# A change to a kernel

A Trainium2 kernel in raw Bass. Each change is traced through the code before it is run; then its result is given, and at the end why.

## The inputs

From the reference program:

~~~python
kernel_name = 'mk_sandwich_d1_jaxref_r8_0cb057'
_drawn_inputs = setup_inputs
def setup_inputs(seed: int=0):
    np.random.seed(seed)
    _w = jnp.asarray
    def _L0_attn_setup():
        import jax, jax.numpy as jnp
        import numpy as np
        import math
        EMB = 256
        HEADS = 16
        HEAD_DIM = EMB // HEADS
        SCALE = math.sqrt(HEAD_DIM)
        def srms_norm(x, eps_min=1e-12):
            d = x.shape[-1]
            xf = x.astype(jnp.float32)
            norm = jnp.linalg.norm(xf * (1.0 / math.sqrt(d)), axis=-1, keepdims=True)
            norm = jnp.maximum(norm, eps_min)
            return (xf / norm).astype(x.dtype)
        key = jax.random.key(seed)
        ks = jax.random.split(key, 6)
        x = jax.random.normal(ks[0], (4, 512, EMB), dtype=jnp.float32)
        std = 1.0 / math.sqrt(EMB)
        Wq = jax.random.normal(ks[1], (EMB, EMB), dtype=jnp.float32) * std
        Wk = jax.random.normal(ks[2], (EMB, EMB), dtype=jnp.float32) * std
        Wv = jax.random.normal(ks[3], (EMB, EMB), dtype=jnp.float32) * std
        Wu = jax.random.normal(ks[4], (EMB, EMB), dtype=jnp.float32) * std
        Wo = jax.random.normal(ks[5], (EMB, EMB), dtype=jnp.float32) * std
        return {'x': x, 'Wq': Wq, 'Wk': Wk, 'Wv': Wv, 'Wu': Wu, 'Wo': Wo}
    _L0_attn_in = _L0_attn_setup()
    def _L0_ffn_setup():
        import jax, jax.numpy as jnp
        import numpy as np
        B, T = (1, 64)
        DIM = 256
        MOE_INTER = 176
        N_EXPERTS = 64
        TOPK = 6
        N_SHARED = 2
        SHARED_INTER = N_SHARED * MOE_INTER
        CAPACITY = 128
        ROUTE_SCALE = 1.0
        key = jax.random.key(seed)
        ks = jax.random.split(key, 8)
        def w(k, shape, fan_in):
            return jax.random.normal(k, shape, jnp.float32) * fan_in ** (-0.5)
        return {'x': jax.random.normal(ks[0], (B, T, DIM), jnp.float32), 'gate_w': w(ks[1], (N_EXPERTS, DIM), DIM), 'w1': w(ks[2], (N_EXPERTS, MOE_INTER, DIM), DIM), 'w2': w(ks[3], (N_EXPERTS, DIM, MOE_INTER), MOE_INTER), 'w3': w(ks[4], (N_EXPERTS, MOE_INTER, DIM), DIM), 'sw1': w(ks[5], (SHARED_INTER, DIM), DIM), 'sw2': w(ks[6], (DIM, SHARED_INTER), SHARED_INTER), 'sw3': w(ks[7], (SHARED_INTER, DIM), DIM)}
    _L0_ffn_in = _L0_ffn_setup()
    _d = {'L0_attn_x': _L0_attn_in['x'], 'L0_attn_Wq': _L0_attn_in['Wq'], 'L0_attn_Wk': _L0_attn_in['Wk'], 'L0_attn_Wv': _L0_attn_in['Wv'], 'L0_attn_Wu': _L0_attn_in['Wu'], 'L0_attn_Wo': _L0_attn_in['Wo'], 'L0_ffn_gate_w': _L0_ffn_in['gate_w'], 'L0_ffn_w1': _L0_ffn_in['w1'], 'L0_ffn_w2': _L0_ffn_in['w2'], 'L0_ffn_w3': _L0_ffn_in['w3'], 'L0_ffn_sw1': _L0_ffn_in['sw1'], 'L0_ffn_sw2': _L0_ffn_in['sw2'], 'L0_ffn_sw3': _L0_ffn_in['sw3']}
    _x0 = _d['L0_attn_x']
    _d['L0_attn_x'] = jax.random.normal(jax.random.fold_in(jax.random.key(seed), 1), (8, 512, 256), dtype=_x0.dtype)
    del _x0
    return _d
def setup_inputs(seed=0):
    import zlib
    import numpy as np
    out = dict(_drawn_inputs(seed))
    spreads = {}
    factors = {}
    for name, (base, spread) in spreads.items():
        noise = np.random.default_rng([zlib.crc32(name.encode()), seed]).standard_normal(out[name].shape)
        drawn = base * np.exp(spread * noise) if base else spread * noise
        out[name] = jnp.asarray(drawn.astype(out[name].dtype))
    for name, factor in factors.items():
        out[name] = (out[name] * factor).astype(out[name].dtype)
    return out
~~~

## The kernel

This version passes the check below. Parts that the changes do not touch are left out, as marked.

~~~python
from contextlib import ExitStack
import concourse.bass as bass
import numpy as np
from concourse import mybir
F32, F32R, F16, BF16 = mybir.dt.float32, mybir.dt.float32r, mybir.dt.float16, mybir.dt.bfloat16
I32, U32 = mybir.dt.int32, mybir.dt.uint32
ALU, ACT, AX = mybir.AluOpType, mybir.ActivationFunctionType, mybir.AxisListType
P = 128
B, L, D = 8, 512, 256
T = L // P
K = D // P
N = B * L
H, DH = 16, 16
E, F, CAP, TOPK = 64, 176, 128, 6
FS = 2 * F
FH = F // 2
FW = 96
EPS, EPS_NORM = 1e-5, 1e-12
ROW = D + E
CHUNKS = [(0, 128), (128, 128), (256, 96)]
CHOICE = 4096
J = T * TOPK
ACC_ROWS = 1 + N + P
WB = 8
AHEAD = 4
NS = 2
YS = 4
XS = 8
SOON, HSTEPS, RANKS = 6, 30, 3
RING = WB * (K * 2 * F + 2 * D)
WORK = RING + XS * ROW + 2 * K * P + 2 * 2 * P
def build(nc, x, wq, wk, wv, wu, wo, gate_w, w13, w2, sw13, sw2, out):
    ctx = ExitStack()
    with ctx:
        def sb(name, shape, dt=F32):
            return ctx.enter_context(nc.sbuf_tensor(name, shape, dt))
        def sem(name):
            return ctx.enter_context(nc.semaphore(name))
        rows = nc.dram_tensor("token_rows", (1 + N, ROW), F32, kind="Internal").ap()
        sums = [nc.dram_tensor(f"sums{j}", (ACC_ROWS, D), F32, kind="Internal").ap() for j in range(2)]
        resid = sb("resid", [P, B, T, D])
        WCOLS = 5 * D
# ... lines 43 to 45 left out
        gate_hi, gate_lo = sb("gate_hi", [P, K, E], F32R), sb("gate_lo", [P, K, E], F32R)
# ... lines 47 to 54 left out
        before = sb("before", [P, P], BF16)
# ... lines 56 to 74 left out
        with ExitStack() as attention:
            def attention_sb(name, shape, dt):
                return attention.enter_context(nc.sbuf_tensor(name, shape, dt))
# ... lines 78 to 81 left out
        class Carve:
            def __init__(self, tensor):
                self.tensor, self.at = tensor, 0
            def take(self, *shape):
                n = int(np.prod(shape))
                view = self.tensor[:, self.at:self.at + n]
                self.at += n
                names = "abcd"[:len(shape)]
                if len(shape) > 1:
                    view = view.rearrange(f"p ({' '.join(names)}) -> p {' '.join(names)}",
                                          **dict(zip(names[1:], shape[1:])))
                return view
        s = Carve(small)
        stats1, mv1, ve1, nm1, r1, shift1 = s.take(T, 6), s.take(T, 2), s.take(T), s.take(T), s.take(T), s.take(T)
        stats2, mv2, ve2, nm2, r2, shift2 = s.take(T, 6), s.take(T, 2), s.take(T), s.take(T), s.take(T), s.take(T)
        stats3, mv3, ve3, nm3, r3, shift3 = s.take(T, 6), s.take(T, 2), s.take(T), s.take(T), s.take(T), s.take(T)
        statsc, mvc, vec, nmc, rc, shiftc = s.take(T, 6), s.take(T, 2), s.take(2, T), s.take(2, T), s.take(2, T), s.take(2, T)
        power, norm = s.take(T * H), s.take(T * H)
        root_work = s.take(T * H)
        top, expsum, expinv, top8 = s.take(T), s.take(T), s.take(T), s.take(T, 8)
        padded = s.take(T, E + 2)
        taken_now = s.take(E)
        code = s.take(E)
        a = Carve(work)
        k_sb, v_sb, xn, u_sb = (a.take(T, D) for _ in range(4))
        q_sb = a.take(K, L)
        kv_sb = a.take(K, P)
        raw_at = a.at
        o_sb, sq, on, un, y_sb = (a.take(T, D) for _ in range(5))
        logit, keys = (a.take(T, E) for _ in range(2))
        xg = a.take(T, ROW)
        gate_cols, gate, replaced = a.take(L), a.take(K, E), a.take(T, E + 2)
        assert a.at <= WORK
        r = Carve(work)
        r.at = raw_at
# ... lines 117 to 133 left out
        CT = T // 2
        CN, SOONER = B * T // CT, 4
        HALVES = T // CT
        GROUPS = [[HALVES * b + h for h in range(HALVES)] for b in range(B - 1)] + [[CN - HALVES + h] for h in range(HALVES)]
# ... lines 138 to 142 left out
        def s0(n):
            here = s0_first.shape[1]
            if n < here:
                return s0_first[:, n]
            return (tu, hT)[(n - here) // 3][:, (n - here) % 3, :].rearrange("p (t d) -> p t d", d=D)
        def half_batch(tensor, n):
            return tensor.rearrange("(p t) d -> p t d", t=T)[:, n % HALVES * CT:(n % HALVES + 1) * CT]
        def tiles_at(n):
            return slice(n % HALVES * CT, (n % HALVES + 1) * CT)
        bank = [ctx.enter_context(nc.psum_tensor(f"bank{j}", [P, 512], F32)) for j in range(8)]
# ... lines 153 to 165 left out
        S = {n: sem(n) for n in names}
# ... lines 167 to 172 left out
        def wait_apart(engine, *waits):
            engine.wait_ge(S["pool_const"], 1)
            for n, v in waits:
                engine.wait_ge(S[n], v)
        def tile_of(t):
            return slice(t * P, (t + 1) * P)
        def half(ap, c_):
            return ap[:, 2 * c_:2 * c_ + 2, :].rearrange("p t d -> p (t d)")
        def token_rows_of(tensor, b, width):
            first = 1 + b * L
            return tensor[first:first + L, 0:width].rearrange("(p t) d -> p t d", t=T)
        def valid(b):
            return 0 <= b < B
        def in_loop(b):
            return 0 <= b < SOON
        def iterations(body):
            for i in range(-2, B + 7):
                body(i)
        def x2T_parts(b):
            if b == B - 2:
                return xT_hi, xT_lo
            return x2T_hi[:, b % RANKS], x2T_lo[:, b % RANKS]
        def up_banks(j):
            return ((4, 5), (6, 7), (4, 5))[j]
        def late_bank(b, n):
            return 5 + (8 * (b - SOON) + n) % 3
        def expert_steps(engine, step, after=2):
            for e in range(E + after):
                step(e)
        def late_step(e, b):
            return e - 2 - HSTEPS * (b - SOON)
        block = ctx.enter_context(nc.Block())
        @block.sync
        def _(sp):
# ... lines 207 to 209 left out
            sp.dma_start(resid[:, 1], x[1].rearrange("(p t) d -> p t d", t=T)).then_inc(dma_x[1], 16)
            sp.dma_start(gate[:, :, :], gate_w).then_inc(S["dma_wg"], 16)
            sp.dma_start(raw_13, sw13).then_inc(S["dma_w13"], 16)
            sp.dma_start(raw_2[:, 0:2, :], sw2[0:2 * P].rearrange("(c p) n -> p c n", p=P)).then_inc(S["dma_w2"], 16)
# ... lines 214 to 216 left out
            sp.wait_ge(S["pool_const"], 1)
            sp.dma_start(rows[0:1, :].rearrange("o (a b) -> o a b", a=2), zeros[0:1, :].rearrange("p (o d) -> p o d", o=1).to_broadcast([1, 2, D])[:, :, 0:ROW // 2]).then_inc(S["dma_zero_rows"], 16)
            sp.dma_start(sums[0][1 + SOON * L:ACC_ROWS, :].rearrange("(p r) d -> p r d", p=P),
                         zeros.rearrange("p (o d) -> p o d", o=1).to_broadcast([P, (N + P - SOON * L) // P, D])).then_inc(S["dma_zero0"], 16)
            sp.dma_start(sums[1][1:ACC_ROWS, :].rearrange("(p r) d -> p r d", p=P),
                         zeros.rearrange("p (o d) -> p o d", o=1).to_broadcast([P, (N + P) // P, D])).then_inc(S["dma_zero1"], 16)
            def load_expert(e):
                slot = e % WB
                sp.dma_start(w13_sb[slot], w13[:, e]).then_inc(dma_w13[slot], 16)
                sp.dma_start(w2_sb[slot][0:FW], w2[:, e]).then_inc(dma_w2[slot], 16)
            def rows_out(b):
                sp.wait_ge(S["act_xn2"], b + 1)
                sp.wait_ge(S["act_scores"], b + 1)
                sp.dma_start(token_rows_of(rows, b, ROW), xg).then_inc(S["dma_rows"], 16)
            def shared_rows_out(b):
                sp.wait_ge(S["act_z"], 2 * b + 2)
                sp.dma_start(token_rows_of(sums[0], b, D), z_sb).then_inc(S["dma_z"], 16)
# ... lines 234 to 261 left out
            def load_sum(j, n):
                sp.dma_start(s1[:, n] if j else s0(n), half_batch(sums[j][1 + n // HALVES * L:1 + (n // HALVES + 1) * L, :], n)).then_inc(dma_s[n], 16)
# ... lines 264 to 280 left out
        def _(pool):
# ... lines 282 to 304 left out
            def norm_factors(r, shift, ve, nm, ready, root, done, value, used=None, uses=1):
                if used is not None and value > 1:
                    pool.wait_ge(S[used], uses * (value - 1))
                pool.wait_ge(S[ready], value)
                pool.tensor_tensor(r, ve, neg_half[:, 0:ve.shape[1]], ALU.pow).then_inc(S[root], 1)
                pool.wait_ge(S[root], value)
                pool.tensor_tensor(shift, nm, r, ALU.mult).then_inc(S[done], 1)
            def row_factors(b):
                norm_factors(r1, shift1, ve1, nm1, "dve_mv1", "pool_root1", "pool_r1", b + 1, "act_xn")
                if b == 0:
                    counters()
            def output_factors(b):
                norm_factors(r2, shift2, ve2, nm2, "dve_mv2", "pool_root2", "pool_r2", b + 1, "act_yn", 2)
            def residual_factors(b):
                norm_factors(r3, shift3, ve3, nm3, "dve_mv3", "pool_root3", "pool_r3", b + 1, "act_xn2")
            def gates(b):
                pool.wait_ge(S["act_u"], 2 * b + 2)
                pool.wait_ge(S["dve_norm"], b + 1)
                if b > 0:
                    pool.wait_ge(S["dve_on"], b)
                pool.tensor_tensor(un.rearrange("p t (h d) -> p (t h) d", d=DH), u_sb.rearrange("p t (h d) -> p (t h) d", d=DH),
                                   norm.rearrange("p (n o) -> p n o", o=1).to_broadcast([P, T * H, DH]), ALU.mult).then_inc(S["pool_un"], 1)
            def residual(b, h):
                pool.wait_ge(S["act_yn"], 2 * b + h + 1)
                two = slice(2 * h, 2 * h + 2)
                pool.tensor_tensor(resid[:, b, two], resid[:, b, two], y_sb[:, two], ALU.add).then_inc(S["pool_x1"], 1)
            def hidden_lo(b, j):
                w = CHUNKS[j][1]
                if b > 0:
                    pool.wait_ge(S["pe_down"], 2 * b)
                pool.wait_ge(S["act_hT"], 3 * b + j + 1)
                pool.tensor_tensor(hT_lo[0:w, j, :], hT[0:w, j, :], hT_hi[0:w, j, :].bitcast(F32), ALU.subtract).then_inc(S["pool_hT"], 1)
            def counters():
                pool.iota(iota_pos[:, :], pattern=[[1, P]], base=0, channel_multiplier=0, allow_small_or_imprecise_dtypes=True)
                pool.iota(iota_e[:, :], pattern=[[1, E]], base=1, channel_multiplier=0, allow_small_or_imprecise_dtypes=True)
                pool.iota(expert_base[:, :, :], pattern=[[0, T], [CHOICE, E]], base=CHOICE, channel_multiplier=0, allow_small_or_imprecise_dtypes=True)
                pool.iota(token_code[:, :, :], pattern=[[L, B], [1, T]], base=-N // 2, channel_multiplier=T, allow_small_or_imprecise_dtypes=True)
                pool.iota(slot_dump[:, :], pattern=[[0, 1]], base=1 + N, channel_multiplier=1, allow_small_or_imprecise_dtypes=True).then_inc(S["pool_const2"], 1)
# ... lines 343 to 362 left out
            def gather(e):
                if e >= XS:
                    pool.wait_ge(S["act_ye"], e - XS + 1)
                pool.indirect_dma_start(out=xe[:, e % XS, :], out_offset=None, in_=rows,
                                        in_offset=bass.IndirectOffsetOnAxis(ap=gather_rows[:, e:e + 1], axis=0)).then_inc(dma_xe[e % XS], 16)
            def scatter(e):
                j = (e + 1) % NS
                if e >= NS:
                    pool.wait_ge(S[f"dma_scatter{j}"], 16 * (e // NS))
                pool.wait_ge(S["act_ye"], e + 1)
                pool.indirect_dma_start(out=sums[j], out_offset=bass.IndirectOffsetOnAxis(ap=scatter_rows[:, e:e + 1], axis=0),
                                        in_=ye[:, e % YS, :], in_offset=None, compute_op=ALU.add).then_inc(S[f"dma_scatter{j}"], 16)
            for e in range(AHEAD):
                gather(e)
            def experts(e):
                if e + AHEAD < E:
                    gather(e + AHEAD)
                if e == 2:
                    pool.wait_ge(S["dma_zero1"], 16)
                if e == 3:
                    pool.wait_ge(S["dma_zero0"], 16)
                    pool.wait_ge(S["dma_z"], 16 * SOON)
                if e >= 2:
                    scatter(e - 2)
            expert_steps(pool, experts)
            def factors(m):
                r_, pieces = m % 2, GROUPS[m]
                tiles = slice(tiles_at(pieces[0]).start, tiles_at(pieces[-1]).stop)
                if m >= 2:
                    pool.wait_ge(S["act_cn"], GROUPS[m - 2][-1] + 1)
                norm_factors(rc[:, r_, tiles], shiftc[:, r_, tiles], vec[:, r_, tiles], nmc[:, r_, tiles], "dve_mvc", "pool_rootc", "pool_rc", m + 1)
            def result_rows(n):
                pool.wait_ge(S["act_cn"], n + 1)
                rows_ = resid[:, n // HALVES, n % HALVES * CT]
                pool.tensor_tensor(rows_, rows_, s0(n)[:, 0], ALU.add).then_inc(S["pool_fin"], 1)
            factors(0)
            for m, pieces in enumerate(GROUPS):
# ... lines 400 to 405 left out
        def _(act):
            def hi_part(out_, in_, done):
                nc.scalar.activation(out_, in_, ACT.Copy).then_inc(S[done], 1)
            def weights_hi(n):
                act.wait_ge(dma_w[n], 16)
                hi_part(w_hi[:, :, n * D:(n + 1) * D], raw_w[:, :, n * D:(n + 1) * D], "act_w")
            def normed(out_, rows_, r, shift, done):
                for t in range(len(rows_)):
                    last = nc.scalar.activation(out_[:, t, 0:D], rows_[t], ACT.Identity, bias=shift[:, t:t + 1], scale=r[:, t:t + 1])
                last.then_inc(S[done], 1)
            def tiles_of(x_):
                return [x_[:, t, :] for t in range(x_.shape[1])]
            def norm_rows(b):
                if b == 0:
                    for n in range(3):
                        weights_hi(n)
                act.wait_ge(S["pool_r1"], b + 1)
                if b > 0:
                    act.wait_ge(S["pe_trx"], 2 * b)
                normed(xn, tiles_of(resid[:, b]), r1, shift1, "act_xn")
            def rows_hi(b, c_):
                if b == 0 and c_ == 0:
                    weights_hi(3)
                if b > 0:
                    act.wait_ge(S["pe_u"], 2 * b)
                    act.wait_ge(S["pe_q"], 2 * b)
                act.wait_ge(S["pe_trx"], 2 * b + c_ + 1)
                hi_part(xT_hi[:, c_, :], bank[2 + c_][:, :], "act_xT")
                if b == 0 and c_ == K - 1:
                    late_weights()
            def late_weights():
                weights_hi(4)
                act.wait_ge(S["dma_w13"], 16)
                hi_part(s13_hi[:, :, :], raw_13, "act_w")
                act.wait_ge(S["dma_w2"], 32)
                hi_part(s2_hi[:, 0:2, :], raw_2[:, 0:2, :], "act_w")
                hi_part(s2_hi[0:FS - 2 * P, 2, :], raw_2[0:FS - 2 * P, 2, :], "act_w")
                act.wait_ge(S["dma_wg"], 16)
                hi_part(gate_hi[:, :, :], gate[:, :, :], "act_w")
            def queries(b, c_):
                act.wait_ge(S["pe_q"], 2 * b + c_ + 1)
                if b > 0:
                    act.wait_ge(S["pe_out"], 2 * b)
                nc.scalar.activation(q_sb[:, c_, :], bank[2 + c_][:, :], ACT.Relu, scale=0.25).then_inc(S["act_q"], 1)
            def keys_values(b, t):
                act.wait_ge(S["pe_kvp"], 4 * b + t + 1)
                if b > 0:
                    act.wait_ge(S["pe_kv"], b)
                nc.scalar.activation(k_sb[:, t, :], bank[t % 2][:, 0:D], ACT.Relu, scale=0.25)
                nc.scalar.activation(v_sb[:, t, :], bank[t % 2][:, D:2 * D], ACT.Copy).then_inc(S["act_kv"], 1)
            def gates(b, h):
                act.wait_ge(S["pe_u"], 2 * b + h + 1)
                if b > 0:
                    act.wait_ge(S["pool_un"], b)
                nc.scalar.activation(half(u_sb, h), bank[h][:, :], ACT.Silu).then_inc(S["act_u"], 1)
            def squares(b, h):
                act.wait_ge(S["pe_out"], 2 * b + h + 1)
                if b == 0:
                    act.wait_ge(S["dve_w"], 8)
                else:
                    act.wait_ge(S["dve_power"], b)
                nc.scalar.activation(half(sq, h), bank[h][:, :], ACT.Square).then_inc(S["act_sq"], 1)
            def outputs(b, h):
                act.wait_ge(S["pe_out"], 2 * b + h + 1)
                if b == 0:
                    act.wait_ge(S["dve_w"], 8)
                else:
                    act.wait_ge(S["dve_on"], b)
                nc.scalar.activation(half(o_sb, h), bank[h][:, :], ACT.Copy).then_inc(S["act_o"], 1)
            def output_hi(b, c_):
                act.wait_ge(S["pe_tro"], 2 * b + c_ + 1)
                if b > 0:
                    act.wait_ge(S["pe_wo"], 2 * b)
                hi_part(oT_hi[:, c_, :], bank[c_][:, :], "act_oT")
            def output_rows(b, h):
                act.wait_ge(S["pool_r2"], b + 1)
                if b > 0:
                    act.wait_ge(S["pool_x1"], 2 * b)
                two = slice(2 * h, 2 * h + 2)
                normed(y_sb[:, two], [bank[6 + h][:, t * D:(t + 1) * D] for t in range(2)], r2[:, two], shift2[:, two], "act_yn")
            def rows_for_experts(b):
                act.wait_ge(S["pool_r3"], b + 1)
                if b > 0:
                    act.wait_ge(S["dma_rows"], 16 * b)
                    act.wait_ge(S["pe_trx2"], 2 * b)
                normed(xg, tiles_of(resid[:, b]), r3, shift3, "act_xn2")
            def gate_rows_hi(b, c_):
                act.wait_ge(S["pe_trx2"], 2 * b + c_ + 1)
                if b == B - 2:
                    act.wait_ge(S["pe_u"], 2 * B)
                    act.wait_ge(S["pe_q"], 2 * B)
                elif b >= RANKS:
                    act.wait_ge(S["pe_up"], 6 * (b - RANKS + 1))
                hi_part(x2T_parts(b)[0][:, c_, :], bank[4 + c_][:, :], "act_x2h")
            def gate_columns(b):
                act.wait_ge(S["pe_gp"], b + 1)
                if b > 0:
                    act.wait_ge(S["pe_gate"], b)
                nc.scalar.activation(gate_cols[0:E, :], bank[3][0:E, :], ACT.Copy).then_inc(S["act_gl"], 1)
            def exponential(b):
                act.wait_ge(S["dve_logit"], b + 1)
                nc.scalar.activation(logit, logit, ACT.Exp).then_inc(S["act_exp"], 1)
            def scores(b):
                act.wait_ge(S["dve_padded"], b + 1)
                nc.scalar.activation(xg[:, :, D:ROW], padded[:, :, 0:E], ACT.Copy).then_inc(S["act_scores"], 1)
            def h_silu(b, j):
                w = CHUNKS[j][1]
                act.wait_ge(S["pe_up"], 6 * b + 2 * j + 1)
                if b > 0:
                    act.wait_ge(S["dve_h"], 3 * (b - 1) + j + 1)
                bank_ = up_banks(j)[0] if in_loop(b) else late_bank(b, 2 * j)
                nc.scalar.activation(tu[0:w, j, :], bank[bank_][0:w, :], ACT.Silu).then_inc(S["act_tu"], 1)
            def h_hidden_hi(b, j):
                w = CHUNKS[j][1]
                act.wait_ge(S["dve_h"], 3 * b + j + 1)
                if b > 0:
                    act.wait_ge(S["pe_down"], 2 * b)
                hi_part(hT_hi[0:w, j, :], hT[0:w, j, :], "act_hT")
            def h_out(b, h):
                act.wait_ge(S["pe_down"], 2 * b + h + 1)
                if in_loop(b):
                    if b > 0:
                        act.wait_ge(S["dma_z"], 16 * b)
                    else:
                        for n in ("dma_zero_rows", "dma_zero0", "dma_zero1"):
                            act.wait_ge(S[n], 16)
                    to, bank_ = z_sb, 4 + h
                else:
                    to, bank_ = z_late[:, b - SOON], late_bank(b, 6 + h)
                nc.scalar.activation(half(to, h), bank[bank_][:, :], ACT.Copy).then_inc(S["act_z"], 1)
            def body(i):
                if valid(i - 5):
# ... lines 538 to 592 left out
            def xeT_copy(e):
                act.wait_ge(S["pe_xeT"], e + 1)
                if e >= 2:
                    act.wait_ge(S["pe_eup"], e - 1)
                nc.scalar.activation(xeT[:, e % 2].rearrange("p k s -> p (k s)"), bank[0][:, 0:D], ACT.Copy).then_inc(S["act_xeT"], 1)
            def silu(e):
                act.wait_ge(S["pe_eup"], e + 1)
                if e >= 2:
                    act.wait_ge(S["dve_hid"], e - 1)
                nc.scalar.activation(silu_a[:, e % 2], bank[2 + e % 2][:, 0:F], ACT.Silu).then_inc(S["act_silu"], 1)
            def hidT_copy(e):
                act.wait_ge(S["pe_hidT"], e + 1)
                if e >= 2:
                    act.wait_ge(S["pe_edown"], e - 1)
                nc.scalar.activation(hidT[0:FH, e % 2].rearrange("p c s -> p (c s)"), bank[1][0:FH, 0:2 * P], ACT.Copy).then_inc(S["act_hidT"], 1)
            def weigh(e):
                act.wait_ge(S["pe_edown"], e + 1)
                if e >= YS:
                    act.wait_ge(S[f"dma_scatter{(e + 1) % NS}"], 16 * ((e - YS) // NS + 1))
                nc.scalar.activation(ye[:, e % YS], bank[4][:, 0:D], ACT.Copy, scale=xe[:, e % XS, D + e:D + e + 1]).then_inc(S["act_ye"], 1)
            act.wait_ge(S["dve_index"], 1)
            xeT_copy(0)
# ... lines 615 to 639 left out
        def _(dve):
            links = {"n": 0}
            def link(ins):
                ins.then_inc(S["dve_link"], 1)
                links["n"] += 1
                dve.wait_ge(S["dve_link"], links["n"])
            def link_apart(ins):
                ins.then_inc(S["dve_link"], 1)
                links["n"] += 1
                wait_apart(dve, ("dve_link", links["n"]))
            def lo_part(out_, in_, hi, sem_name):
                nc.vector.tensor_tensor(out_, in_, hi.bitcast(F32), ALU.subtract).then_inc(S[sem_name], 1)
            def norm_stats(rows_, stats, mv, ve, nm, mv_done, *ready):
                wait_apart(dve, *ready)
                for t in range(len(rows_)):
                    last = nc.vector.bn_stats(stats[:, t, :], rows_[t])
                link_apart(last)
                for t in range(len(rows_)):
                    last = nc.vector.bn_aggr(mv[:, t, :], stats[:, t, :])
                link(last)
                nc.vector.tensor_scalar(ve, mv[:, :, 1], EPS, None, ALU.add)
                nc.vector.tensor_scalar(nm, mv[:, :, 0], -1.0, None, ALU.mult).then_inc(S[mv_done], 1)
            def row_stats(b):
                dve.wait_ge(dma_x[b], 16)
                norm_stats([resid[:, b, t, :] for t in range(T)], stats1, mv1, ve1, nm1, "dve_mv1", *([("pool_r1", b)] if b > 0 else []))
            def weights_lo(n):
                dve.wait_ge(S["act_w"], n + 1)
                lo_part(w_lo[:, :, n * D:(n + 1) * D], raw_w[:, :, n * D:(n + 1) * D], w_hi[:, :, n * D:(n + 1) * D], "dve_w")
            def late_weights():
                weights_lo(4)
                dve.wait_ge(S["act_w"], 8)
                lo_part(s13_lo[:, :, :], raw_13, s13_hi[:, :, :], "dve_w")
                lo_part(s2_lo[:, 0:2, :], raw_2[:, 0:2, :], s2_hi[:, 0:2, :], "dve_w")
                lo_part(s2_lo[0:FS - 2 * P, 2, :], raw_2[0:FS - 2 * P, 2, :], s2_hi[0:FS - 2 * P, 2, :], "dve_w")
                dve.wait_ge(S["act_w"], 9)
                lo_part(gate_lo[:, :, :], gate[:, :, :], gate_hi[:, :, :], "dve_w")
            def rows_lo(b, c_):
                if b == 0 and c_ == 0:
                    for n in range(4):
                        weights_lo(n)
                dve.wait_ge(S["act_xT"], 2 * b + c_ + 1)
                lo_part(xT_lo[:, c_, :], bank[2 + c_][:, :], xT_hi[:, c_, :], "dve_xT")
            def token_codes():
                dve.wait_ge(S["pool_const2"], 2)
                nc.vector.scalar_tensor_tensor(token_code[:, :, :].rearrange("p b t -> p (b t)"), token_code[:, :, :].rearrange("p b t -> p (b t)"), 0.0,
                                               token_code[:, :, :].rearrange("p b t -> p (b t)"), ALU.is_ge, ALU.add).then_inc(S["dve_const"], 1)
                dve.wait_ge(S["dve_const"], 1)
                nc.vector.tensor_copy(token_code2[:, :, :, :].rearrange("p b t q -> p (b t) q"), token_code[:, :, :].rearrange("p b (t o) -> p (b t) o", o=1).to_broadcast([P, B * T, 2]))
            def own_blocks(b):
                if b > 0:
                    dve.wait_ge(S["pe_out"], 2 * b)
                else:
                    dve.wait_ge(S["pool_const2"], 1)
                dve.wait_ge(S["pe_kv"], b + 1)
                nc.vector.tensor_tensor(kv_sb, bank[3][:, 0:K * P].rearrange("p (k n) -> p k n", k=K),
                                        block_mask[:, :].rearrange("p (o n) -> p o n", o=1).to_broadcast([P, K, P]), ALU.mult).then_inc(S["dve_kv"], 1)
                if b == 0:
                    late_weights()
                    token_codes()
            def head_power(b):
                dve.wait_ge(S["act_sq"], 2 * b + 2)
                link(nc.vector.tensor_reduce(power, sq.rearrange("p t (h d) -> p (t h) d", d=DH), AX.X, ALU.add))
                nc.vector.tensor_scalar(power, power, 1.0 / DH, EPS_NORM ** 2, ALU.mult, ALU.max).then_inc(S["dve_power"], 1)
            def head_root(b):
                dve.wait_ge(S["dve_power"], b + 1)
# ... lines 705 to 716 left out
            def output(b):
                dve.wait_ge(S["pool_un"], b + 1)
                dve.wait_ge(S["act_o"], 2 * b + 2)
                if b > 0:
                    dve.wait_ge(S["pe_tro"], 2 * b)
                nc.vector.tensor_tensor(on, o_sb, un, ALU.mult).then_inc(S["dve_on"], 1)
            def output_lo(b, c_):
                dve.wait_ge(S["act_oT"], 2 * b + c_ + 1)
                lo_part(oT_lo[:, c_, :], bank[c_][:, :], oT_hi[:, c_, :], "dve_oT")
            def output_stats(b):
                y = [bank[6 + t // 2][:, (t % 2) * D:(t % 2 + 1) * D] for t in range(T)]
                norm_stats(y, stats2, mv2, ve2, nm2, "dve_mv2", ("pe_wo", 2 * b + 2), *([("pool_r2", b)] if b > 0 else []))
            def residual_stats(b):
                norm_stats([resid[:, b, t, :] for t in range(T)], stats3, mv3, ve3, nm3, "dve_mv3", ("pool_x1", 2 * b + 2), *([("pool_r3", b)] if b > 0 else []))
            def gate_rows_lo(b, c_):
                dve.wait_ge(S["act_x2h"], 2 * b + c_ + 1)
                hi, lo = x2T_parts(b)
                lo_part(lo[:, c_, :], bank[4 + c_][:, :], hi[:, c_, :], "dve_x2l")
            def highest(b):
                dve.wait_ge(S["pe_gate"], b + 1)
                lg = bank[2][:, 0:T * E].rearrange("p (t e) -> p t e", t=T)
                link(nc.vector.tensor_reduce(top, lg, AX.X, ALU.max))
                nc.vector.tensor_tensor(logit, lg, top.rearrange("p (t o) -> p t o", o=1).to_broadcast([P, T, E]), ALU.subtract).then_inc(S["dve_logit"], 1)
            def softmax(b):
                dve.wait_ge(S["act_exp"], b + 1)
                link(nc.vector.tensor_reduce(expsum, logit, AX.X, ALU.add))
                link(nc.vector.reciprocal(expinv, expsum))
                if b > 0:
                    dve.wait_ge(S["act_scores"], b)
                nc.vector.tensor_tensor(padded[:, :, 0:E], logit, expinv.rearrange("p (t o) -> p t o", o=1).to_broadcast([P, T, E]), ALU.mult).then_inc(S["dve_padded"], 1)
            def choose(b):
                wait_apart(dve, ("dve_padded", b + 1))
                for t in range(T):
                    last = nc.vector.max(top8[:, t, :], padded[:, t, :])
                link_apart(last)
                for t in range(T):
                    last = nc.vector.match_replace(replaced[:, t, :], top8[:, t, :], padded[:, t, :], -1.0)
                link(last)
                if b > 0:
                    dve.wait_ge(S["pe_pos"], b)
                nc.vector.tensor_scalar(sel[:, :, :], replaced[:, :, 0:E], 0.0, None, ALU.is_lt).then_inc(S["dve_sel"], 1)
            def slot_keys(b):
                dve.wait_ge(S["pe_pos"], b + 1)
                nc.vector.tensor_tensor(keys, bank[2][:, 0:T * E].rearrange("p (t e) -> p t e", t=T), sel[:, :, :], ALU.mult).then_inc(S["dve_keys"], 1)
            def chosen_before(b):
                if b == B - 1:
                    return
                dve.wait_ge(S["pe_pos"], b + 1)
                link(nc.vector.tensor_reduce(taken_now, sel[:, :, :].rearrange("p t e -> p e t"), AX.X, ALU.add))
                nc.vector.tensor_tensor(taken[:, :], taken[:, :], taken_now, ALU.add).then_inc(S["dve_taken"], 1)
            def choices(b):
                wait_apart(dve, ("dve_keys", b + 1))
                for t in range(T):
                    last = nc.vector.max(key8[:, t, :], keys[:, t, :])
                link_apart(last)
                link(nc.vector.tensor_copy(key_i[:, :].rearrange("p (t j) -> p t j", t=T), key8[:, :, 0:TOPK]))
                nc.vector.tensor_scalar(pos_i[:, :], key_i[:, :], CHOICE - 1, None, ALU.bitwise_and)
                link(nc.vector.tensor_scalar(e_i[:, :], key_i[:, :], CHOICE.bit_length() - 1, None, ALU.logical_shift_right))
                nc.vector.tensor_copy(pos_h[:, :, :], pos_i[:, :].rearrange("p (j o) -> p j o", o=1).to_broadcast([P, J, 2]))
                link(nc.vector.tensor_copy(e_h[:, :, :], e_i[:, :].rearrange("p (j o) -> p j o", o=1).to_broadcast([P, J, 2])))
            def matches(out_, numbers, counted):
                n = counted.shape[1] // 2
                return nc.vector.tensor_tensor(out_.rearrange("p j (n q) -> p j n q", q=2),
                                               numbers.rearrange("p j (o q) -> p j o q", o=1).to_broadcast([P, J, n, 2]),
                                               counted.rearrange("p (o n q) -> p o n q", o=1, q=2).to_broadcast([P, J, n, 2]), ALU.is_equal)
            def onehot_expert(b):
                if b > 0:
                    dve.wait_ge(S["pe_table"], b)
                matches(onehot_e[:, :, :], e_h[:, :, :], iota_e[:, :]).then_inc(S["dve_expert"], 1)
            def onehot_slot(b):
                if b > 0:
                    dve.wait_ge(S["pe_table"], b)
                matches(onehot_pos[:, :, :], pos_h[:, :, :], iota_pos[:, :]).then_inc(S["dve_onehot"], 1)
            def codes(b):
                dve.wait_ge(S["dve_expert"], b + 1)
                by_tile = onehot_e[:, :, :].rearrange("p (t j) (n q) -> p t (j n) q", t=T, q=2)
                code_b = token_code2[:, b].rearrange("p t (o q) -> p t o q", o=1).to_broadcast([P, T, TOPK * E // 2, 2])
                nc.vector.tensor_tensor(by_tile, by_tile, code_b, ALU.mult).then_inc(S["dve_onehot"], 1)
            def add_table(b):
                dve.wait_ge(S["pe_table"], b + 1)
                nc.vector.tensor_tensor(table[:, :], table[:, :], bank[6][:, 0:E], ALU.add).then_inc(S["dve_table"], 1)
            def index():
                dve.wait_ge(S["dve_table"], B)
                cd = table[:, :]
                neg, used = logit[:, 0, :], logit[:, 1, :]
                nc.vector.tensor_scalar(neg, cd, 0.0, float(N // 2), ALU.is_lt, ALU.add)
                link(nc.vector.tensor_scalar(used, cd, 0.0, None, ALU.not_equal))
                link(nc.vector.tensor_tensor(code, cd, neg, ALU.add))
                link(nc.vector.tensor_tensor(code, code, used, ALU.mult))
                link(nc.vector.tensor_scalar(used, used, -1.0, 1.0, ALU.mult, ALU.add))
                nc.vector.tensor_copy(gather_rows[:, :], code)
                nc.vector.scalar_tensor_tensor(scatter_rows[:, :], used, slot_dump[:, 0:1], code, ALU.mult, ALU.add).then_inc(S["dve_index"], 1)
            def h_hidden(b, j):
                w = CHUNKS[j][1]
                dve.wait_ge(S["act_tu"], 3 * b + j + 1)
                dve.wait_ge(S["pe_up"], 6 * b + 2 * j + 2)
                if b > 0:
                    dve.wait_ge(S["act_hT"], 3 * (b - 1) + j + 1)
                    if b <= SOON:
                        dve.wait_ge(S["pool_hT"], 3 * (b - 1) + j + 1)
                    else:
                        dve.wait_ge(S["dve_hT"], 3 * (b - 1 - SOON) + j + 1)
                bank_ = up_banks(j)[1] if in_loop(b) else late_bank(b, 2 * j + 1)
                nc.vector.tensor_tensor(hT[0:w, j, :], tu[0:w, j, :], bank[bank_][0:w, :], ALU.mult).then_inc(S["dve_h"], 1)
            def h_hidden_lo(b, j):
                w = CHUNKS[j][1]
                dve.wait_ge(S["pe_down"], 2 * b)
                dve.wait_ge(S["act_hT"], 3 * b + j + 1)
                lo_part(hT_lo[0:w, j, :], hT[0:w, j, :], hT_hi[0:w, j, :], "dve_hT")
# ... lines 826 to 875 left out
            def hidden_rows(e):
                dve.wait_ge(S["act_silu"], e + 1)
                if e >= 2:
                    dve.wait_ge(S["pe_hidT"], e - 1)
                nc.vector.tensor_tensor(hid[:, e % 2], silu_a[:, e % 2], bank[2 + e % 2][:, F:2 * F], ALU.mult).then_inc(S["dve_hid"], 1)
            def experts(e):
                if e < E:
                    hidden_rows(e)
                for b in range(SOON, B):
                    at_ = late_step(e, b)
                    for j in range(3):
                        if at_ == 8 * j + 8:
                            h_hidden(b, j)
                        if at_ == 8 * j + 10:
                            h_hidden_lo(b, j)
            expert_steps(dve, experts)
            LAG = 4
            for n in range(CN + LAG):
                if n < CN:
# ... lines 895 to 897 left out
                    if b >= SOON:
                        add.then_inc(S["dve_const"], 1)
                        dve.wait_ge(S["dve_const"], 2 + n - SOON * HALVES)
                        dve.wait_ge(S["act_z"], 2 * b + 2)
                        add = nc.vector.tensor_tensor(s0(n)[:, 1], s0(n)[:, 1], z_late[:, b - SOON, n % HALVES * CT + 1], ALU.add)
                    add.then_inc(S["dve_total"], 1)
                if 1 <= n <= CN and n - 1 == GROUPS[group_of[n - 1]][-1]:
                    m = group_of[n - 1]
# ... lines 906 to 913 left out
                    nc.vector.tensor_scalar(vec[:, r_, tiles], mvc[:, tiles, 1], EPS, None, ALU.add)
                    nc.vector.tensor_scalar(nmc[:, r_, tiles], mvc[:, tiles, 0], -1.0, None, ALU.mult).then_inc(S["dve_mvc"], 1)
                if n < CN:
                    dve.wait_ge(S["pe_total"], n + 1)
# ... lines 918 to 920 left out
                if n >= LAG:
                    m_ = n - LAG
                    dve.wait_ge(S["act_cn"], m_ + 1)
                    rows_ = resid[:, m_ // HALVES, m_ % HALVES * CT + 1]
                    nc.vector.tensor_tensor(rows_, rows_, s0(m_)[:, 1], ALU.add).then_inc(S["dve_fin"], 1)
        @block.tensor
        def _(pe):
            ALL = slice(None)
            def product(out_, pairs, start=True, stop=True):
                for n, ((ah, al), (bh, bl)) in enumerate(pairs):
                    first, last_ = start and n == 0, stop and n == len(pairs) - 1
                    nc.tensor.matmul(out_, ah, bh, start=first, stop=False)
                    nc.tensor.matmul(out_, ah, bl, start=False, stop=False)
                    last = nc.tensor.matmul(out_, al, bh, start=False, stop=last_)
                return last
            def transposes(src, c_, bank_, done):
                for t in range(T):
                    last = nc.tensor.transpose(bank[bank_][:, tile_of(t)], src[:, t, c_ * P:(c_ + 1) * P], ident[:, :])
                last.then_inc(S[done], 1)
            def parts(hi, lo, *index):
                return hi[index], lo[index]
# ... lines 942 to 951 left out
                if c_ == 1:
                    if 1 <= b <= 3:
                        pe.wait_ge(S["dve_kv"], b)
                    elif b >= 4:
                        pe.wait_ge(S["act_gl"], b - 3)
                transposes(xn, c_, 2 + c_, "pe_trx")
            def rows_ready(b):
                pe.wait_ge(S["act_xT"], 2 * b + 2)
                pe.wait_ge(S["dve_xT"], 2 * b + 2)
            def queries(b, c_):
                rows_ready(b)
                if b == 0 and c_ == 0:
                    pe.wait_ge(S["dve_w"], 1)
                if c_ == 0:
                    if b >= 4:
                        pe.wait_ge(S["dve_logit"], b - 3)
                    else:
                        pe.wait_ge(S["dve_xT"], 2 * b + 1)
                if c_ == 1:
                    pe.wait_ge(S["dve_xT"], 2 * b + 2)
                last = product(bank[2 + c_][:, :], [(parts(w_hi, w_lo, ALL, k, slice(c_ * P, (c_ + 1) * P)), parts(xT_hi, xT_lo, ALL, k, ALL)) for k in range(K)])
                last.then_inc(S["pe_q"], 1)
            def keys_values(b, t):
                if t == 0:
                    rows_ready(b)
                if b == 0 and t == 0:
                    pe.wait_ge(S["dve_w"], 3)
                if t == 0:
                    if b >= 1:
                        pe.wait_ge(S["act_sq"], 2 * b - 1)
                if t == 1:
# ... lines 983 to 990 left out
            def gates(b, h):
                if h == 0:
                    rows_ready(b)
                if b == 0 and h == 0:
                    pe.wait_ge(S["dve_w"], 4)
                if h == 0:
                    pe.wait_ge(S["act_kv"], 4 * b + 3)
# ... lines 998 to 1003 left out
            def blocks_kv(b):
                pe.wait_ge(S["act_kv"], 4 * b + 4)
                pe.wait_ge(S["act_q"], 2 * b + 2)
                for c_ in range(K):
                    for t in range(T):
                        last = nc.tensor.matmul(bank[3][:, c_ * P:(c_ + 1) * P], k_sb[:, t, c_ * P:(c_ + 1) * P], v_sb[:, t, c_ * P:(c_ + 1) * P],
                                                start=(t == 0), stop=(t == T - 1))
                last.then_inc(S["pe_kv"], 1)
# ... lines 1012 to 1042 left out
            def output_product(b, h):
                pe.wait_ge(S["act_oT"], 2 * b + 2)
                pe.wait_ge(S["dve_oT"], 2 * b + 2)
                if b == 0 and h == 0:
                    pe.wait_ge(S["dve_w"], 5)
                if h == 0:
                    if 1 <= b <= 2:
# ... lines 1050 to 1078 left out
            def gate_product(b):
                pe.wait_ge(S["act_x2h"], 2 * b + 2)
                pe.wait_ge(S["dve_x2l"], 2 * b + 2)
                if b == 0:
                    pe.wait_ge(S["dve_w"], 9)
                if b >= 5:
                    pe.wait_ge(S["act_gl"], b)
                else:
                    pe.wait_ge(S["dve_kv"], b + 4)
                hi, lo = x2T_parts(b)
                last = product(bank[3][0:E, :], [(parts(gate_hi, gate_lo, ALL, k, ALL), parts(hi, lo, ALL, k, ALL)) for k in range(K)])
                last.then_inc(S["pe_gp"], 1)
            def logits(b):
                pe.wait_ge(S["act_gl"], b + 1)
                if b >= 4:
                    pe.wait_ge(S["dve_keys"], b)
                else:
                    pe.wait_ge(S["dve_xT"], 2 * b + 9)
                for t in range(T):
                    last = nc.tensor.transpose(bank[2][:, t * E:(t + 1) * E], gate_cols[0:E, tile_of(t)], ident[0:E, 0:E])
                last.then_inc(S["pe_gate"], 1)
            def positions(b):
                pe.wait_ge(S["dve_sel"], b + 1)
                if b == 0:
                    pe.wait_ge(S["pool_const2"], 2)
                else:
                    pe.wait_ge(S["dve_taken"], b)
                if b >= 4:
                    pe.wait_ge(S["dve_logit"], b + 1)
                else:
                    pe.wait_ge(S["act_q"], 2 * b + 9)
                every = bank[2][:, 0:T * E].rearrange("p (t e) -> p t e", t=T)
                def to_tiles(rows_, first):
                    return rows_.rearrange("p (o e) -> p o e", o=1).to_broadcast([P, T - first, E])
                nc.tensor.matmul(every, ones[0:1, :], expert_base[:, :, :], start=True, stop=False)
                nc.tensor.matmul(every, ones[:, :], to_tiles(taken[:, :], 0), start=False, stop=False)
                for t in range(T):
                    nc.tensor.matmul(every, before[:, :], to_tiles(sel[:, t, :], 0), start=False, stop=False)
                for t in range(T - 1):
                    last = nc.tensor.matmul(every[:, t + 1:T], same[:, :], to_tiles(sel[:, t, :], t + 1), start=False, stop=t == T - 2)
                last.then_inc(S["pe_pos"], 1)
            def queue_table(b):
                pe.wait_ge(S["dve_onehot"], 2 * b + 2)
                if b == 0:
                    pe.wait_ge(S["act_yn"], 2 * b + 5)
                elif b == 7:
                    pe.wait_ge(S["dve_table"], b)
                else:
                    pe.wait_ge(S["act_tu"], 3 * b - 1)
                for j in range(J):
                    last = nc.tensor.matmul(bank[6][:, 0:E], onehot_pos[:, j, :], onehot_e[:, j, :], start=(j == 0), stop=(j == J - 1))
                last.then_inc(S["pe_table"], 1)
# ... lines 1131 to 1169 left out
            def h_up(b, j, part, ks=range(K)):
                o, w = CHUNKS[j]
                if 0 in ks:
                    if in_loop(b):
                        if j == 0 and part == 0:
                            pe.wait_ge(S["dve_x2l"], 2 * b + 2)
                            if b == 0:
                                pe.wait_ge(S["dve_w"], 8)
                        h_free(b, j, part)
                    else:
# ... lines 1180 to 1187 left out
            def h_down_tile(b, t, bank_):
                last = product(bank[bank_][:, (t % 2) * D:(t % 2 + 1) * D],
                               [((hT_hi[0:w, j, tile_of(t)], hT_lo[0:w, j, tile_of(t)]), (s2_hi[0:w, j, :], s2_lo[0:w, j, :]))
                                for j, (_, w) in enumerate(CHUNKS)])
                if t % 2:
                    last.then_inc(S["pe_down"], 1)
# ... lines 1194 to 1208 left out
            def late_down(b, t):
                if t == 0:
                    pe.wait_ge(S["act_hT"], 3 * b + 3)
                    pe.wait_ge(S["dve_hT"], 3 * (b - SOON) + 3)
                if t % 2 == 0:
                    late_free(b, 6 + t // 2)
                h_down_tile(b, t, late_bank(b, 6 + t // 2))
# ... lines 1216 to 1270 left out
            def tokens_T(e):
                pe.wait_ge(dma_xe[e % XS], 16 * (e // XS + 1))
                if e >= 1:
                    pe.wait_ge(S["act_xeT"], e)
                for c_ in range(K):
                    last = nc.tensor.transpose(bank[0][:, c_ * P:(c_ + 1) * P], xe[:, e % XS, c_ * P:(c_ + 1) * P], ident[:, :])
                last.then_inc(S["pe_xeT"], 1)
            def expert_up(e):
                slot = e % WB
                pe.wait_ge(dma_w13[slot], 16 * (e // WB + 1))
                pe.wait_ge(S["act_xeT"], e + 1)
                if e >= 2:
                    pe.wait_ge(S["dve_hid"], e - 1)
                for c_ in range(K):
                    last = nc.tensor.matmul(bank[2 + e % 2][:, 0:2 * F], xeT[:, e % 2, c_, :], w13_sb[slot][:, c_, :], start=(c_ == 0), stop=(c_ == K - 1))
                last.then_inc(S["pe_eup"], 1)
            def hidden_T(e):
                pe.wait_ge(S["dve_hid"], e + 1)
                if e >= 1:
                    pe.wait_ge(S["act_hidT"], e)
                for c_ in range(2):
                    last = nc.tensor.transpose(bank[1][0:FH, c_ * P:(c_ + 1) * P], hid[:, e % 2, c_ * FH:(c_ + 1) * FH], ident[:, :])
                last.then_inc(S["pe_hidT"], 1)
            def expert_down(e):
                slot = e % WB
                pe.wait_ge(dma_w2[slot], 16 * (e // WB + 1))
                pe.wait_ge(S["act_hidT"], e + 1)
                if e >= 1:
                    pe.wait_ge(S["act_ye"], e)
                else:
                    pe.wait_ge(S["act_z"], 2 * SOON)
                for c_ in range(2):
                    last = nc.tensor.matmul(bank[4][:, 0:D], hidT[0:FH, e % 2, c_, :], w2_sb[slot][0:FH, c_, :], start=(c_ == 0), stop=(c_ == 1))
                last.then_inc(S["pe_edown"], 1)
# ... lines 1305 to 1334 left out
def kernel(L0_attn_x, L0_attn_Wq, L0_attn_Wk, L0_attn_Wv, L0_attn_Wu, L0_attn_Wo, L0_ffn_gate_w, L0_ffn_w1, L0_ffn_w2,
# ... lines 1336 to 1338 left out
    def features_first(w):
        return np.asarray(w).T.reshape(K, P, -1).transpose(1, 0, 2)
    w1, w2, w3 = (np.asarray(w) for w in (L0_ffn_w1, L0_ffn_w2, L0_ffn_w3))
    both = np.concatenate([w1, w3], axis=1)
# ... lines 1343 to 1353 left out
    aps = [nc.dram_tensor(n, a.shape, mybir.dt.from_np(a.dtype), kind="ExternalInput").ap() for n, a in arrays.items()]
    result = nc.dram_tensor("result", (B, L, D), F32, kind="ExternalOutput").ap()
# ... lines 1356 to 1359 left out
~~~

## The check

Each version is built for the chip and then run in the instruction-level simulator with its race detector on. The run must end, and the outputs must be finite and agree with the reference within bounds. A version can fail by a data race, a semaphore race, a deadlock, NaN or inf, wrong values, a read of memory that it has not written, or a refusal by the build. The simulator fills memory that was never written with NaN and refuses most reads of bytes that still belong to an earlier tile.

## Change 1, to the kernel above

~~~diff
--- before.py
+++ after.py
@@ -98,7 +98,7 @@
         statsc, mvc, vec, nmc, rc, shiftc = s.take(T, 6), s.take(T, 2), s.take(2, T), s.take(2, T), s.take(2, T), s.take(2, T)
         power, norm = s.take(T * H), s.take(T * H)
         root_work = s.take(T * H)
-        top, expsum, expinv, top8 = s.take(T), s.take(T), s.take(T), s.take(T, 8)
+        lowest, expsum, expinv, top8 = s.take(T), s.take(T), s.take(T), s.take(T, 8)
         padded = s.take(T, E + 2)
         taken_now = s.take(E)
         code = s.take(E)
@@ -441,7 +441,7 @@
                 hi_part(s2_hi[:, 0:2, :], raw_2[:, 0:2, :], "act_w")
                 hi_part(s2_hi[0:FS - 2 * P, 2, :], raw_2[0:FS - 2 * P, 2, :], "act_w")
                 act.wait_ge(S["dma_wg"], 16)
-                hi_part(gate_hi[:, :, :], gate[:, :, :], "act_w")
+                nc.scalar.activation(gate_hi[:, :, :], gate[:, :, :], ACT.Copy, scale=-1.0).then_inc(S["act_w"], 1)
             def queries(b, c_):
                 act.wait_ge(S["pe_q"], 2 * b + c_ + 1)
                 if b > 0:
@@ -504,7 +504,11 @@
                 nc.scalar.activation(gate_cols[0:E, :], bank[3][0:E, :], ACT.Copy).then_inc(S["act_gl"], 1)
             def exponential(b):
                 act.wait_ge(S["dve_logit"], b + 1)
-                nc.scalar.activation(logit, logit, ACT.Exp).then_inc(S["act_exp"], 1)
+                if b > 0:
+                    act.wait_ge(S["dve_padded"], b)
+                for t in range(T):
+                    last = nc.scalar.activation(logit[:, t, :], bank[2][:, t * E:(t + 1) * E], ACT.Exp, bias=lowest[:, t:t + 1], scale=-1.0, accum_out=expsum[:, t:t + 1])
+                last.then_inc(S["act_exp"], 1)
             def scores(b):
                 act.wait_ge(S["dve_padded"], b + 1)
                 nc.scalar.activation(xg[:, :, D:ROW], padded[:, :, 0:E], ACT.Copy).then_inc(S["act_scores"], 1)
@@ -672,7 +676,7 @@
                 lo_part(s2_lo[:, 0:2, :], raw_2[:, 0:2, :], s2_hi[:, 0:2, :], "dve_w")
                 lo_part(s2_lo[0:FS - 2 * P, 2, :], raw_2[0:FS - 2 * P, 2, :], s2_hi[0:FS - 2 * P, 2, :], "dve_w")
                 dve.wait_ge(S["act_w"], 9)
-                lo_part(gate_lo[:, :, :], gate[:, :, :], gate_hi[:, :, :], "dve_w")
+                nc.vector.scalar_tensor_tensor(gate_lo[:, :, :], gate[:, :, :], -1.0, gate_hi[:, :, :].bitcast(F32), ALU.mult, ALU.subtract).then_inc(S["dve_w"], 1)
             def rows_lo(b, c_):
                 if b == 0 and c_ == 0:
                     for n in range(4):
@@ -735,11 +739,11 @@
             def highest(b):
                 dve.wait_ge(S["pe_gate"], b + 1)
                 lg = bank[2][:, 0:T * E].rearrange("p (t e) -> p t e", t=T)
-                link(nc.vector.tensor_reduce(top, lg, AX.X, ALU.max))
-                nc.vector.tensor_tensor(logit, lg, top.rearrange("p (t o) -> p t o", o=1).to_broadcast([P, T, E]), ALU.subtract).then_inc(S["dve_logit"], 1)
+                if b > 0:
+                    dve.wait_ge(S["act_exp"], b)
+                nc.vector.tensor_reduce(lowest, lg, AX.X, ALU.min).then_inc(S["dve_logit"], 1)
             def softmax(b):
                 dve.wait_ge(S["act_exp"], b + 1)
-                link(nc.vector.tensor_reduce(expsum, logit, AX.X, ALU.add))
                 link(nc.vector.reciprocal(expinv, expsum))
                 if b > 0:
                     dve.wait_ge(S["act_scores"], b)
~~~

### Trace

1. The diff, hunk by hunk.
- Small carve: `top` becomes `lowest`, same `s.take(T)`, same offset.
- ACT `late_weights`: `gate_hi` is written with `scale=-1.0`, still one increment of `act_w`.
- ACT `exponential(b)`: new wait on `dve_padded` at b for b > 0. Four activations read `bank[2]` and `lowest`, and write `logit` and `expsum`. The last increments `act_exp`.
- DVE `late_weights`: `gate_lo` comes from a `scalar_tensor_tensor`, one increment of `dve_w`.
- DVE `highest(b)`: the subtraction and one link go. A wait on `act_exp` at b is added, and a min reduction of bank 2 increments `dve_logit`.
- DVE `softmax(b)`: the sum reduction and its link go.

2. Is the sign arithmetic right? `gate_hi` is the rounded -g, and `gate_lo` is g * -1 - gate_hi, the remainder of -g. The product in bank 3 is therefore the negated logits, and the copy and transposes carry it unchanged into bank 2. The minimum of -l is -max(l). The activation computes exp(-1 * (-l) + lowest) = exp(l - max). Values agree with the old formula.

3. Are the increments kept? `act_w` still reaches 9 after the gate, and `dve.wait_ge(S["act_w"], 9)` precedes the read of `gate_hi`. `dve_w` still counts 9 at the gate, matching `pe.wait_ge(S["dve_w"], 9)`. `links["n"]` counts itself, so two dropped links disturb no value.

4. Operand legality. ScalarE may read fp32 PSUM. The bias `lowest[:, t:t + 1]` is a [P, 1] operand, and the scale is an immediate. The output `logit[:, t, :]` has 64 elements, as does `bank[2][:, t * E:(t + 1) * E]`. The accumulator output sums along the free dimension, giving one column of `expsum` per tile. The DVE operation has two SBUF tensors, both starting at partition 0.

5. Is `expsum` or `logit` overwritten too early? `exponential(1)` waits `dve_padded` >= 1, which comes after the reciprocal and multiplication of softmax(0). At b = 7 it waits for 7, after softmax(6). For the first write, b = 0, neither buffer has an earlier user printed in this chain. `softmax(b)` reads both after `act_exp` b + 1, attached to the fourth activation; ScalarE is strict FIFO. These edges hold.

6. Is `lowest` overwritten while ACT reads it? `highest(b)` waits `act_exp` >= b, and exponential(b - 1) is then complete. Its reader waits `dve_logit` b + 1. As to a cycle, exponential(1) needs softmax(0), which needs exponential(0); highest(1) needs exponential(0). Every edge points to an earlier batch or an earlier stage, so the printed edges form no cycle.

7. Who now uses bank 2? Formerly DVE read it twice in `highest`, and `dve_logit` came on the second read, so `dve_logit` meant "bank 2 is finished with". After the change `dve_logit` only means that the minimum has been taken. ACT starts reading the bank from that same value: `act.wait_ge(S["dve_logit"], b + 1)`. Every PE writer that takes `dve_logit` as release of bank 2 needs a check.

8. First such writer, `positions(b)`. It waits `dve_sel` b + 1. `dve_sel` is after `wait_apart(dve, ("dve_padded", b + 1))`, and `dve_padded` b + 1 is after `act_exp` b + 1. ACT is finished with the bank before this write, for b = 0, 4 and 7 alike. `logits(b)` for b >= 4 waits `dve_keys` b, which needs positions(b - 1), hence exponential(b - 1). These close.

9. Second writer, `queries(b, 0)`, which writes all of `bank[2 + c_]` = bank 2. For b >= 4 it waits `pe.wait_ge(S["dve_logit"], b - 3)`. At b = 4 the value is 1, the increment of highest(0). Is logits(0) really in the bank just before queries(4, 0)? logits(0) waits `dve_xT` 9, rows_lo(4, 0), which is the reader of the transposes of batch 4 in bank 2. positions(0) waits `act_q` 9, the ACT read of queries(4, 0). So the bank goes rows_T(4, 0), logits(0), queries(4, 0), positions(0). The query product comes directly after the logits.

10. What orders exponential(0) before queries(4, 0)? `dve_logit` >= 1 releases both ACT and PE. The remaining waits are `rows_ready(4)`: `act_xT` >= 10 and `dve_xT` >= 10, the second halves of the hi and lo parts of batch 4. Neither names `act_exp` or `dve_padded`. The positions wait comes too late, since positions(0) is after the query product. The matmul with `start=True` may overwrite columns 0 to 255 while ACT is still reading tiles 0 to 3, and TensorE writing with ScalarE reading one bank in all quadrants is a collision by the Trainium skill's PSUM page.

11. Could the ACT queue supply the order? Yes, if exponential(b - 4) is issued before rows_hi(b, 1), so that `act_xT` 2b + 2 implies it; or on DVE, if softmax(b - 4) precedes rows_lo(b, 1). The ACT and DVE bodies are left out, so neither order is shown. Exponential(0) cannot start before rows_lo(4, 0), since logits(0) needs `dve_xT` 9, so it would have to sit in the narrow gap between the two halves. A pipeline that issues both halves of the rows together leaves it after them.

12. Middle and last trips: queries(5, 0) with value 2 against exponential(1), and queries(7, 0) with value 4 against exponential(3), have the same gap. For batches 4 to 7 of the gating no later query product exists, so the gap is present in four places only.

13. Bank 3 is not affected: `gate_columns` is unchanged, and `gate_product` waits `act_gl` or `dve_kv` as before. `index()` uses `logit[:, 0, :]` after `dve_table` 8, which follows softmax(7), so the reuse of `logit` is ordered.

14. Weighing: arithmetic, operands, counts and the small buffers hold on the printed lines. The one open place is the new ACT read of bank 2 against `queries(b, 0)` for b = 4 to 7, whose release value still belongs to the DVE read. Unless the hidden body order closes it, the race detector is expected to report ACT reading bank 2 against the TensorE write, first at batch 4, before any wrong value would be compared.

Verdict before the run: it fails with a data race (chance of passing: 27 in 100).

### Result

The version failed with a data race.

~~~text
PsumBankConflict: PSUM bank conflict (core 0): PE WRITE(bank2) and the earlier Activation READ(bank2) both use PSUM bank 2, partitions 0-31, and nothing orders them: the earlier instruction is Activation instruction #124 and engine PE is only synchronized with Activation instructions through #120.
Prior Instruction I-1560 : ACT Activation out=[dt.float32@work_set+10688:[[13312, 128], [1, 64]], dt.float32@small_set+407:[[900, 128], [1, 1]]] in=[dt.float32@bank2_set+192:[[512, 128], [1, 64]], dt.float32@small_set+403:[[900, 128], [1, 1]], -1, 0] func=ActivationFunctionType.Exp  update:S[act_exp]++1
Current Instruction I-5364 :  PE Matmult wait:S[dve_logit]>=1 out=[dt.float32@bank2_set:[[512, 128], [1, 512]]] in=[dt.float32r@xT_hi_set:[[1024, 128], [1, 512]], dt.float32r@w_hi_set:[[2560, 128], [1, 128]]] start_tensor_calc=True stop_tensor_calc=False tile_size=(128, 128) tile_position=(0, 0) 
~~~

## Trying a fix

Step 10 names it: I-1560, the tile 3 Exp of `exponential(0)` (Activation #124), reads bank 2 while I-5364, first matmul of `queries(4, 0)`, waits only `dve_logit` >= 1. PE's knowledge stops at #120. That wait must count `act_exp` instead, for batches 4 to 7.

~~~diff
--- before.py
+++ after.py
@@ -969,5 +969,5 @@
                 if c_ == 0:
                     if b >= 4:
-                        pe.wait_ge(S["dve_logit"], b - 3)
+                        pe.wait_ge(S["act_exp"], b - 3)
                     else:
                         pe.wait_ge(S["dve_xT"], 2 * b + 1)
~~~

`act_exp` at b - 3 follows all four reads of `exponential(b - 4)`, which itself follows the DVE minimum, so both readers of bank 2 are finished. `positions` is already covered through `dve_sel`. A cycle would need that exponential to wait, directly or through another engine, for PE work from the product onward, such as `pe_q` of batch b; the message shows the batch 0 activation running before the product, so this is unlikely. Left-out writers of bank 2 and left-out queue orders remain the risk. Chance of passing: 87 in 100.

The patched version passed the check.

The pass confirms that `act_exp` at b - 3 closes the gap and that the left-out queue orders allow the wait; the patched version was not run on a chip. It cures the fault and keeps the whole change. The query products of batches 4 to 7 give up only the unsafe overlap with the exponential. "must count `act_exp`" is too strong: `dve_padded` at b - 3 also follows those reads. No other printed place needs mending.

## Why change 1 failed

The deciding rule is on the Trainium skill's PSUM page and is enforced by the message: two engines must not use one bank and quadrant at once. Before the change, `dve_logit` came on DVE's subtraction, its last read of the logits, so that one increment truly released bank 2. By that page, an overlap on the chip raises `PSUM_COLLISION` and mostly gives the reader wrong data; this was not run there.

The trace in hindsight. The trace's forecast was right, for the real cause. Step 10 decided it, and step 7 gave the reason, the changed meaning of the increment.

Step 11 rested on the left-out bodies and left its doubt open. The message settles it: the ACT order does not cover the read. Step 8's closure of `positions` holds on printed lines, and the patched version passes with that wait unchanged. The small-buffer edges of steps 5 and 6 also stand unchanged there.

To carry over. When a read of a PSUM bank moves to another engine, list every wait on the old reader's semaphore and ask whether it meant "bank free". A later writer of the same bank and quadrant must be ordered after the new reader's completion, by its own wait unless another chain already implies it.
